# A change to a kernel

A Trainium2 kernel in raw Bass. Each change is traced through the code before it is run; then its result is given, and at the end why.

## The inputs

The reference program's inputs, by name, type and shape:

~~~text
x: float32 [6250, 128]
src: int32 [100000]
dst: int32 [100000]
edge_type_100: int32 [100000]
edge_type_8: int32 [100000]
L0_gnn_relation_embeds: float32 [100, 128]
L0_gnn_mlp_w1: float32 [128, 512]
L0_gnn_mlp_b1: float32 [512]
L0_gnn_mlp_w2: float32 [512, 128]
L0_gnn_mlp_b2: float32 [128]
L0_gnn_c_r: float32 [1, 128]
L0_gnn_W: float32 [128, 128]
L0_gnn_W_r: float32 [128, 128]
L0_gnn_a: float32 [384]
L1_gnn_weight: float32 [8, 128, 128]
L1_gnn_bias: float32 [128]
~~~

## The kernel

This version passes the check below. Parts that the changes do not touch are left out, as marked.

~~~python
from contextlib import ExitStack
import concourse.bass as bass
from concourse import mybir
ALU = mybir.AluOpType
ACT = mybir.ActivationFunctionType
ENG = mybir.EngineType
F32 = mybir.dt.float32
BF16 = mybir.dt.bfloat16
I32 = mybir.dt.int32
ds = bass.ds
P = 128
N, D = 6250, 128
NW = -(-N // P)
LASTN = N - (NW - 1) * P
E = 100000
EP, EC = 125, 800
R = 100
HID = 512
HK = HID // P
R8 = 8
F_DST, F_POS, F_SRC, F_TYPE, F_MSG, NF = 0, 1, 2, 3, 4, 5
C_A3, C_ONE, C_SRC, C_TYPE, ROW = 128, 129, 130, 131, 132
ACC = 130
T_S, TC, TS = 129, 229, 230
# ... lines 25 to 38 stand in the diff
KS = -(-BLOCKS_S // P)
TAIL = P * QB
TWO_PI_A = 6.28125
# ... lines 42 to 48 stand in the diff
        def sb(name, shape, dt=F32):
            return ctx.enter_context(nc.sbuf_tensor(name, shape, dt))
        def sem(name):
            return ctx.enter_context(nc.semaphore(name))
        def dram(name, shape, dt=F32):
            return nc.dram_tensor(name, shape, dt, kind="Internal").ap()
        bank = [ctx.enter_context(nc.psum_tensor(f"bank{i}", [P, 512], F32)) for i in range(8)]
# ... lines 56 to 60 left out
        iota_c = sb("iota_c", [P, P])
        iota_p = sb("iota_p", [P, 1])
        iota_cb = sb("iota_cb", [P, P], BF16)
        ident = sb("ident", [P, P])
# ... lines 65 to 75 stand in the diff
        rec = area[0:EP, 0:EC * NF].rearrange("p (c f) -> p c f", f=NF)
        edge_i = {k: column(n, I32) for n, k in enumerate(("src", "dst", "t100", "t8"))}
        hi_i = column(4, I32)
        hi = {"src": column(5, BF16)[:, 0:EC], "dst": column(5, BF16)[:, EC:2 * EC]}
        mask = column(6, BF16)[:, 0:EC]
        rank = column(7)
# ... lines 82 to 93 stand in the diff
        padded = sb("padded", [P, NW])
        junkw = sb("junkw", [P, NW])
# ... lines 96 to 106 left out
        xs = sb("xs", [P, NW, D])
        stats = sb("stats", [P, NW, 6])
# ... lines 109 to 111 left out
        ln_r = sb("ln_r", [P, NW])
        ln_b = sb("ln_b", [P, NW])
# ... lines 114 to 121 stand in the diff
        wsb = sb("wsb", [P, 2, P])
        emb_sb = sb("emb_sb", [R, D])
# ... lines 124 to 127 left out
        b1_sb = sb("b1_sb", [P, HK])
        b2_sb = sb("b2_sb", [P, 1])
# ... lines 130 to 140 stand in the diff
        rel_a = sb("rel_a", [P, 2, GA])
# ... lines 142 to 148 stand in the diff
        whole = early[:, (HK + 1) * R:(HK + 2) * R]
        oneT_a = sb("oneT_a", [P, 2, CB, P], BF16)
        ring = NW * ACC
        rows_a = area[:, ring:ring + HB * GA * ROW].rearrange("p (h j f) -> p h j f", h=HB, j=GA)
        rows_b = area[:, ring:ring + HB * CB * ROW].rearrange("p (h b q f) -> p h b q f", h=HB, b=GB, q=QB)
        onew_b = area[:, ring + HB * CB * ROW:ring + HB * CB * ROW + 2 * CB * P].rearrange(
            "p (h s e) -> p h s e", h=2, s=CB)
        msg_c = area[:, ring:ring + HC * GC * D].rearrange("p (g j d) -> p g j d", g=HC, j=GC)
        rel_b = sb("rel_b", [P, 2, GB, QB])
        junk_b = sb("junk_b", [P, CB, R], BF16)
        sel_b = sb("sel_b", [P, 2, CB])
# ... lines 160 to 165 stand in the diff
        msg_o = area[:, NW * ACC:NW * ACC + HR * R8 * D].rearrange("p (t c) -> p t c", t=HR)
        edges_in = sem("edges_in")
        weights_in = sem("weights_in")
# ... lines 169 to 171 left out
        vstep = sem("vstep")
        pstep = sem("pstep")
        counted = sem("counted")
# ... lines 175 to 177 left out
        table_out = sem("table_out")
        tables = sem("tables")
# ... lines 180 to 185 stand in the diff
        slot_out = sem("slot_out")
        tails_made = sem("tails_made")
# ... lines 188 to 191 left out
        hid_copied = sem("hid_copied")
        theta_done = sem("theta_done")
# ... lines 194 to 201 stand in the diff
        h_ready = sem("h_ready")
        h_turned = sem("h_turned")
# ... lines 204 to 211 left out
        a_one = [sem(f"a_one{h}") for h in range(2)]
        a_turned = [sem(f"a_turned{h}") for h in range(2)]
        a_oneT = [sem(f"a_oneT{h}") for h in range(2)]
# ... lines 215 to 218 left out
        b_one = [sem(f"b_one{h}") for h in range(2)]
        b_turned = [sem(f"b_turned{h}") for h in range(2)]
# ... lines 221 to 235 stand in the diff
        c_msg = [sem(f"c_msg{g}") for g in range(HC)]
        c_sum = [sem(f"c_sum{g}") for g in range(HC)]
        c_added = [sem(f"c_added{g}") for g in range(HC)]
        x_done = sem("x_done")
        out_done = sem("out_done")
        def entries(engine, side, which, first, count, top):
            _, values = nc.values_load_multi_w_load_instructions(
# ... lines 243 to 247 left out
        def since(eng, s, value):
            if not isinstance(value, int) or value > 0:
                eng.wait_ge(s, value)
        def turns(eng, count):
            def run(body):
                body(0)
                with eng.Fori(1, count) as i:
                    body(i)
            return run
        class Chain:
            def __init__(self, eng, s):
                self.eng, self.s, self.n, self.k = eng, s, 0, 0
            def link(self, ins):
# ... lines 261 to 266 stand in the diff
                    self.first, self.each, self.start = self.n, each, start
                    self.n = self.first + (i - start) * each
            def end(self, count):
                assert self.k == self.each, (self.k, self.each)
                self.n, self.k = self.first + (count - self.start) * self.each, 0
# ... lines 272 to 275 left out
        def _(sp):
# ... lines 277 to 280 left out
            sp.dma_start(wsb[:, 0, :], W).then_inc(weights_in, 16)
            sp.dma_start(wsb[:, 1, :], W_r).then_inc(weights_in, 16)
            sp.dma_start(emb_sb[:, :], emb).then_inc(weights_in, 16)
            sp.dma_start(w1_sb[:, :], w1).then_inc(weights_in, 16)
            sp.dma_start(w2_sb[:, :, :], w2.rearrange("(k p) n -> p k n", p=P)).then_inc(weights_in, 16)
            sp.dma_start(w8_sb[:, :, :], w8.rearrange("r p n -> p r n")).then_inc(weights_in, 16)
            with nc.allow_non_contiguous_dma(reason="short vectors turned onto the partitions"):
                sp.dma_start(b1_sb[:, :], b1.rearrange("(k p) -> p k", p=P)).then_inc(weights_in, 16)
# ... lines 289 to 304 stand in the diff
                sp.dma_start(tabi_d[s].rearrange("t (p k) -> p t k", p=P), wo_i[:, :, 0:k]).then_inc(table_out, 16)
                sp.wait_ge(table_out, 32 * (n + 1))
                sp.dma_start(tab_i[s][:, :], tabi_d[s]).then_inc(tables, 16)
                sp.dma_start(tab_w[s][:, :], tabw_d[s].rearrange("(o c) -> o c", o=1).to_broadcast([P, P * k])).then_inc(tables, 16)
            sp.wait_ge(tables, 64)
            sp.wait_ge(tails_out, 32)
            sp.wait_ge(recs_out, 1)
            @turns(sp, TURNS_A)
            def _(i):
                for k in range(HB):
                    since(sp, a_idx[k], i)
                    o = entries(ENG.SP, "d", 0, (i * HB + k) * GA, GA, E)
                    for j in range(GA):
                        sp.dma_start(rec_a[:, k, j, :], rec_d[ds(o[j], P), :]).then_inc(a_rec[k], 16)
            for k in range(HB):
                sp.wait_ge(a_sent[k], 16 * GA * TURNS_A)
            def load_rows(i, k):
                since(sp, b_sum[k], i)
                o = entries(ENG.SP, "s", 0, (i * HB + k) * GB, GB, E)
                for b in range(GB):
                    sp.dma_start(rows_b[:, k, b, :, :], rows_d[ds(o[b], P * QB), :].rearrange(
                        "(p q) f -> p q f", q=QB)).then_inc(b_rows[k], 16)
            @turns(sp, TURNS_B)
            def _(i):
                for k in range(HB):
                    load_rows(i, k)
            load_rows(TURNS_B, 0)
            msg_v = msg_d.rearrange("(w p r) d -> p w (r d)", p=P, r=R8)
# ... lines 333 to 340 stand in the diff
                for g in range(HC):
                    since(sp, c_msg[g], 16 * GC * i)
                    since(sp, c_one[g], i)
                    o = entries(ENG.SP, "d", 0, i * (GC * HC) + g * GC, GC, E)
                    for j in range(GC):
                        sp.dma_start(rec_c[:, g, j, :], rec_d[ds(o[j], P), :]).then_inc(c_rec[g], 16)
            sp.wait_ge(x_done, 1)
            sp.dma_start(out[0:(NW - 1) * P, :].rearrange("(w p) d -> p w d", p=P), xs[:, 0:NW - 1, :]).then_inc(out_done, 16)
# ... lines 349 to 351 left out
        def _(pool):
            steps = Chain(pool, pstep)
# ... lines 354 to 368 left out
                    nc.gpsimd.tensor_tensor(pos["src"][:, :], pos["src"][:, :], part[t % 2][:, :], ALU.add).then_inc(part_added, 1)
# ... lines 370 to 374 left out
            with pool.If(unsorted):
                pool.wait_ge(posd_made, 1)
                with pool.Fori(0, EC) as c:
                    nc.gpsimd.tensor_copy(idx_slot[:, :], pos_i[:, ds(c, 1)])
                    nc.gpsimd.tensor_copy(rec_slot[:, :], rec[:, ds(c, 1), :].rearrange("p c f -> p (c f)")).then_inc(pstep, 1)
                    pool.wait_ge(pstep, steps.k + 1 + c)
                    pool.sem_inc(held, 1)
# ... lines 382 to 385 left out
                    pool.sem_inc(held, 1)
            with pool.Else():
# ... lines 388 to 395 stand in the diff
                    pool.wait_ge(a_idx[k], i + 1)
                    pool.wait_ge(a_rows[k], i + 1)
                    pool.sem_inc(held, 1)
                    for j in range(GA):
                        nc.gpsimd.indirect_dma_start(
                            out=rows_d[0:E, :], out_offset=bass.IndirectOffsetOnAxis(ap=idx_a[:, k, j:j + 1], axis=0),
                            in_=rows_a[:, k, j, :], in_offset=None, bounds_check=E - 1,
                            oob_is_err=False).then_inc(a_sent[k], 16)
            @turns(pool, TURNS_B)
            def _(i):
                for k in range(HB):
                    p, n = k % 2, 2 * i + k // 2
# ... lines 408 to 416 stand in the diff
                for g in range(HC):
                    pool.wait_ge(c_rec[g], 16 * GC * (i + 1))
                    since(pool, c_sum[g], i)
                    pool.sem_inc(held, 1)
                    for j in range(GC):
                        nc.gpsimd.indirect_dma_start(
                            out=msg_c[:, g, j, :], out_offset=None, in_=msg_d[:, :],
                            in_offset=bass.IndirectOffsetOnAxis(ap=rec_c[:, g, j, F_MSG:F_MSG + 1].bitcast(I32), axis=0),
                            bounds_check=NW * P * R8 - 1, oob_is_err=False).then_inc(c_msg[g], 16)
        @block.vector
        def _(dve):
            v = nc.vector
            steps = Chain(dve, vstep)
# ... lines 430 to 454 stand in the diff
            link(v.tensor_reduce(falls[:, 0:1], mask[:, 0:EC - 1], mybir.AxisListType.X, ALU.add))
            link(v.tensor_scalar(nexthi[0:EP - 1, :], nexthi[0:EP - 1, :], 7, None, ALU.arith_shift_right))
# ... lines 457 to 469 stand in the diff
                link(v.tensor_tensor_scan(upto[k][:, :], tot[k][:, :], tot[k][:, :], 0.0, ALU.add, ALU.bypass))
                link(v.tensor_tensor(junkw[:, :], upto[k][:, :], tot[k][:, :], ALU.subtract))
                link(v.tensor_tensor(base[k][:, :], bank[n][0:EP, 64:64 + NW], junkw[0:EP, :], ALU.add))
            v.tensor_scalar(unsorted_i[:, :], bank[0][0:1, 128:129], 1.0, None, ALU.min).then_inc(flag_i, 1)
            for n, (s, k, size, kk, off) in enumerate((("d", "dst", P, KD, 0), ("s", "src", P * QB, KS, KD))):
# ... lines 475 to 481 left out
                for c in range(kk):
                    number = chunk_no[:, off + c:off + c + 1]
                    link(v.tensor_scalar(junkw[:, :], cumblk[:, :], number, 0.0, ALU.is_le, ALU.add,
                                         accum_out=wcol[:, c:c + 1]))
# ... lines 486 to 507 left out
            def norm(n):
# ... lines 509 to 514 left out
                v.tensor_scalar(ln_v[:, :], ln_v[:, :], 1e-5, None, ALU.add).then_inc(var_ready, 1)
                dve.wait_ge(std_ready, n)
# ... lines 517 to 538 stand in the diff
                                    ALU.subtract).then_inc(rest_mid, 1)
                def lower(t):
                    dve.wait_ge(mid, i * HR + t + 1)
                    v.tensor_tensor(part_of_table(i * HR + t, 2), rest[:, t, 0:TC], part_of_table(i * HR + t, 1),
                                    ALU.subtract).then_inc(low, 1)
# ... lines 544 to 554 stand in the diff
            dve.wait_ge(part_added, NW)
            v.tensor_copy(rec[:, :, F_POS], pos["src"][:, :])
            v.tensor_copy(rec[:, :, F_SRC], edge_i["src"][:, :])
            v.tensor_copy(rec[:, :, F_TYPE], edge_i["t100"][:, :])
            v.scalar_tensor_tensor(rec[:, :, F_MSG].bitcast(I32), edge_i["src"][:, :], float(R8), edge_i["t8"][:, :],
                                   ALU.mult, ALU.add).then_inc(recs_made, 1)
            dve.wait_ge(flag_i, 1)
# ... lines 562 to 567 stand in the diff
                            lambda: v.tensor_tensor_scan(rank[:, :], mask[:, :], mask[:, :], base["dst"][:, ds(b, 1)],
                                                         ALU.add, ALU.max),
                            lambda: v.tensor_tensor(part[0][:, :], mask[:, :], rank[:, :], ALU.mult),
                            lambda: v.tensor_tensor(pos["dst"][:, :], pos["dst"][:, :], part[0][:, :], ALU.add))):
                        make().then_inc(posd_step, 1)
                        dve.wait_ge(posd_step, 4 * b + t + 1)
                v.tensor_copy(pos_i[:, :], pos["dst"][:, :]).then_inc(posd_made, 1)
            dve.wait_ge(tables, 64)
            @turns(dve, TURNS_A)
            def _(i):
                steps.turn(i, 3 * HB)
                for k in range(HB):
                    p, n = k % 2, 2 * i + k // 2
                    dve.wait_ge(a_rec[k], 16 * GA * (i + 1))
                    link(v.tensor_tensor(rel_a[:, p, :], rec_a[:, k, :, F_DST],
                                         tab_w["d"][:, ds((i * HB + k) * GA, GA)], ALU.subtract))
                    since(dve, a_turned[p], n)
                    for j in range(GA):
                        last = v.tensor_scalar(one_a[:, p, j, :], iota_cb[:, :], rel_a[:, p, j:j + 1], None, ALU.is_equal)
                    last.then_inc(a_one[p], 1)
                    link(v.scalar_tensor_tensor(q_a[:, p, :], rel_a[:, p, :], -127.0, rel_a[:, p, :], ALU.add, ALU.mult))
                    link(v.tensor_scalar(m_a[:, p, :], q_a[:, p, :], 0.0, OUT, ALU.is_gt, ALU.mult))
                    since(dve, a_sent[k], 16 * GA * i)
                    v.tensor_copy(rows_a[:, k, :, C_SRC:ROW], rec_a[:, k, :, F_SRC:F_TYPE + 1])
                    v.tensor_tensor(idx_a[:, k, :], m_a[:, p, :], rec_a[:, k, :, F_POS], ALU.add).then_inc(a_idx[k], 1)
            steps.end(TURNS_A)
            def one_hot(i, k):
                p, n = k % 2, 2 * i + k // 2
                dve.wait_ge(b_rows[k], 16 * GB * (i + 1))
# ... lines 597 to 610 stand in the diff
                                                  ALU.is_equal, ALU.mult, accum_out=sel_b[:, p, s:s + 1])
# ... lines 612 to 619 stand in the diff
                since(dve, b_added[(k - 1) % 2], 2 * i + (k + 1) // 2)
                for b in range(GB):
                    here = acc[:, ds(w[b], 1), :].rearrange("p o c -> p (o c)")
                    ins = v.tensor_tensor(here, here, bank[6 + k % 2][:, b * ACC:(b + 1) * ACC], ALU.add)
                    if b < GB - 1:
                        link(ins)
                ins.then_inc(b_added[k % 2], 1)
# ... lines 627 to 633 stand in the diff
                    if k:
                        add_sums(i, k - 1)
                    elif not isinstance(i, int):
                        add_sums(i - 1, HB - 1)
# ... lines 638 to 640 left out
            link(v.tensor_scalar(ln_d[:, :], acc[:, :, C_ONE], 0.0, 1e-12, ALU.is_equal, ALU.mult))
            link(v.tensor_tensor(ln_d[:, :], ln_d[:, :], acc[:, :, C_ONE], ALU.add))
# ... lines 643 to 659 stand in the diff
            def _(i):
                for t in range(HR + 1):
                    if t < HR:
                        dve.wait_ge(h_turned, NW + i * HR + t + 1)
                        v.tensor_copy(hT[:, t, :], bank[t % 2][:, 0:P]).then_inc(hT_ready, 1)
# ... lines 665 to 672 stand in the diff
                for g in range(HC):
                    dve.wait_ge(c_rec[g], 16 * GC * (i + 1))
# ... lines 675 to 677 left out
                    for j in range(GC):
                        last = v.tensor_scalar(one_c[:, g, j, :], iota_c[:, :], rel_c[:, g, j:j + 1], None, ALU.is_equal)
                    last.then_inc(c_one[g], 1)
                for g in range(HC):
# ... lines 682 to 686 left out
                    v.sem_inc(c_added[g], 1)
            steps.end(TURNS_C)
            v.sem_inc(x_done, 1)
# ... lines 690 to 695 stand in the diff
            for k in range(HK):
                s.activation(hidT[:, k, :], bank[5][:, k * R:(k + 1) * R], ACT.Relu, bias=b1_sb[:, k:k + 1])
            s.copy(wa[:, :], bank[6][:, 0:3]).then_inc(hid_copied, 1)
            act.wait_ge(angle, 1)
            s.activation(whole[:, :], th[:, :], ACT.Sin).then_inc(cosine, 1)
            def norm_turn(n, t, i):
                since(act, h_turned, (n - 1) * NW + i * HR)
                w = i * HR + t
                s.activation(h_t[:, t, :], xs[:, ds(w, 1), :].rearrange("p o d -> p (o d)"), ACT.Relu,
                             bias=ln_b[:, ds(w, 1)], scale=ln_r[:, ds(w, 1)]).then_inc(h_ready, 1)
# ... lines 706 to 709 left out
            def _(i):
                for t in range(HR):
                    norm_turn(1, t, i)
                for t in range(HR + 2):
                    if t < HR:
                        act.wait_ge(h_turned, i * HR + t + 1)
                        s.copy(hT[:, t, :], bank[t % 2][:, 0:P]).then_inc(hT_ready, 1)
                    if 1 <= t <= HR:
                        act.wait_ge(dense, i * HR + t)
                        s.copy(part_of_table(i * HR + t - 1, 0), bank[2 + (t - 1) % 4][:, 0:TC]).then_inc(high, 1)
                    if t >= 2:
                        act.wait_ge(rest_mid, i * HR + t - 1)
                        s.copy(part_of_table(i * HR + t - 2, 1), rest[:, t - 2, 0:TC]).then_inc(mid, 1)
# ... lines 723 to 729 left out
            def _(i):
                for pair in range(0, HB, 2):
                    for k in (pair, pair + 1):
                        copy_turned(a_turned, a_got, a_oneT, k % 2, 2 * i + k // 2, GA)
                    for k in (pair, pair + 1):
                        p, n = k % 2, 2 * i + k // 2
# ... lines 736 to 743 stand in the diff
            def _(i):
# ... lines 745 to 757 stand in the diff
            @turns(act, NW // HR)
            def _(i):
# ... lines 760 to 768 stand in the diff
            def mm(o, l, r, start=True, stop=True):
                return t_.matmul(o, l, r, start=start, stop=stop)
            pe.wait_ge(consts, 2)
            pe.wait_ge(weights_in, 16 * 11)
            t_.transpose(bank[4][:, 0:P], wsb[:, 0, :], ident[:, :])
            t_.transpose(bank[4][:, P:2 * P], wsb[:, 1, :], ident[:, :])
            t_.transpose(bank[4][:, 2 * P:2 * P + R], emb_sb[:, :], ident[0:R, 0:R]).then_inc(weightsT, 1)
# ... lines 776 to 799 left out
            def _(i):
                for t in range(HR + 1):
                    if t < HR:
                        turn_features(1, i, t)
                    if t >= 1:
                        pe.wait_ge(hT_ready, i * HR + t)
                        since(pe, rest_mid, i * HR + max(t - 4, 0))
                        to = bank[2 + (t - 1) % 4][:, 0:TC]
                        mm(to, hT[:, t - 1, :], rhs1[:, 0:TC], True, False)
# ... lines 809 to 825 stand in the diff
                        pe.wait_ge(a_oneT[p], n + 1)
# ... lines 827 to 833 stand in the diff
                        last.then_inc(a_got[p], 1)
            def src_scores(i, k):
                p, n = k % 2, 2 * i + k // 2
                w = entries(ENG.PE, "s", 1, (i * HB + k) * GB, GB, NW - 1)
                pe.wait_ge(b_oneT[p], n + 1)
                since(pe, b_lr[p], n)
                for j in range(CB):
                    to = bank[2 + 2 * p + j // 4][:, (j % 4) * R:(j % 4 + 1) * R]
                    for c in range(3):
                        last = mm(to, oneT_a[:, p, j, :],
                                  table[:, ds(w[j // QB], 1), c, T_S:TC].rearrange("p o c -> p (o c)"), c == 0, c == 2)
# ... lines 845 to 858 stand in the diff
                    src_scores(i, k)
                    if k:
# ... lines 861 to 871 stand in the diff
                    if t < HR:
# ... lines 873 to 886 stand in the diff
                    pe.wait_ge(c_one[g], i + 1)
                    pe.wait_ge(c_msg[g], 16 * GC * (i + 1))
                    since(pe, c_added[g], i)
                    for j in range(GC):
                        last = mm(bank[g][:, j * D:(j + 1) * D], one_c[:, g, j, :], msg_c[:, g, j, :])
                    last.then_inc(c_sum[g], 1)
# ... lines 893 to 910 left out
~~~

## The check

Each version is built for the chip and then run in the instruction-level simulator with its race detector on. The run must end, and the outputs must be finite and agree with the reference within bounds. A version can fail by a data race, a semaphore race, a deadlock, NaN or inf, wrong values, a read of memory that it has not written, or a refusal by the build. The simulator fills memory that was never written with NaN and refuses most reads of bytes that still belong to an earlier tile.

## Change 1, to the kernel above

~~~diff
--- before.py
+++ after.py
@@ -25,14 +25,14 @@
 FAR = 1.0e6
 OUT = 1048576.0
 HB = 4
-GA = 6
+GA = 4
 TURNS_A = -(-(-(-E // P) + NW) // (HB * GA))
 CHUNKS_D = TURNS_A * HB * GA
 QB, GB = 4, 2
 CB = QB * GB
 TURNS_B = -(-(-(-E // (P * QB)) + NW) // (HB * GB))
 BLOCKS_S = TURNS_B * HB * GB + GB
-GC, HC = 4, 3
+GC, HC = 4, 4
 TURNS_C = CHUNKS_D // (GC * HC)
 assert TURNS_C * GC * HC == CHUNKS_D
 KD = -(-CHUNKS_D // P)
@@ -42,7 +42,7 @@
 TWO_PI_B = 0.0019350051879882812
 TWO_PI_C = 6.283185307179586 - TWO_PI_A - TWO_PI_B
 PI = 3.1415925
-EXP_TOP = -88.7225
+TOP = 3.4028234e38
 ROUND = 12582912.0
 def build(nc, x, src, dst, t100, t8, emb, w1, b1, w2, b2, c_r, W, W_r, a, w8, bias, out):
     with ExitStack() as ctx:
@@ -65,11 +65,10 @@
         identb = sb("identb", [P, P], BF16)
         before = sb("before", [P, P])
         ones = sb("ones", [P, P])
-        ones3 = sb("ones3", [3, P], BF16)
         far = sb("far", [P, QB * ROW])
         farrec = sb("farrec", [P, QB * NF])
         chunk_no = sb("chunk_no", [P, KD + KS])
-        area = sb("area", [P, EC * (NF + 13)])
+        area = sb("area", [P, EC * (NF + 13) + 16])
         def column(n, dt=F32):
             view = area[0:EP, EC * (NF + n):EC * (NF + n + 1)]
             return view if dt == F32 else view.bitcast(dt)
@@ -82,12 +81,15 @@
         part = [column(8), column(9)]
         pos = {"src": column(10), "dst": column(11)}
         pos_i = column(12, I32)
+        unread = [column(n, BF16)[:, f:f + EC] for n in (7, 8, 9, 12) for f in (0, EC)]
         nexthi = sb("nexthi", [EP, 1], I32)
         nexthif = sb("nexthif", [EP, 1])
         cnt = {k: sb(f"cnt_{k}", [EP, NW]) for k in ("src", "dst")}
         tot = {k: sb(f"tot_{k}", [P, NW]) for k in ("src", "dst")}
         upto = {k: sb(f"upto_{k}", [P, NW]) for k in ("src", "dst")}
         base = {k: sb(f"base_{k}", [EP, NW]) for k in ("src", "dst")}
+        signs = sb("signs", [EP, NW + 1])
+        halves = sb("halves", [EP, NW])
         nblk = sb("nblk", [P, NW])
         nblk_i = sb("nblk_i", [P, NW], I32)
         cumblk = sb("cumblk", [P, NW])
@@ -114,8 +116,9 @@
         HR = 7
         h_t = sb("h_t", [P, HR, D])
         hT = sb("hT", [P, HR, P])
-        rest = area[:, 0:HR * TS].rearrange("p (t c) -> p t c", t=HR)
+        rest = area[:, EC * (NF + 11):EC * (NF + 11) + HR * TS].rearrange("p (t c) -> p t c", t=HR)
         table = sb("table", [P, NW, 3, TS], BF16)
+        signs_out = table[0:EP, :, :, :].rearrange("p w k c -> p (w k c)")[:, 0:HR * EC].rearrange("p (t c) -> p t c", t=HR)
         acc = area[:, 0:NW * ACC].rearrange("p (w c) -> p w c", c=ACC)
         rinv = sb("rinv", [P, NW])
         ez = area[:, NW * ACC:NW * ACC + HR * D].rearrange("p (t c) -> p t c", t=HR)
@@ -130,11 +133,10 @@
         cr_sb = sb("cr_sb", [P, 1])
         a_sb = sb("a_sb", [P, 3])
         w8_sb = sb("w8_sb", [P, R8, P])
-        bias_sb = sb("bias_sb", [1, P])
-        bias3 = sb("bias3", [1, 3, P], BF16)
-        biasr = sb("biasr", [1, 2, P])
-        biasm = sb("biasm", [3, R8, P], BF16)
+        bias_sb = sb("bias_sb", [P, P])
         wa = sb("wa", [P, 3])
+        xn = area[:, NW * ACC + HR * D:NW * ACC + 2 * HR * D].rearrange("p (t c) -> p t c", t=HR)
+        xn_stats = sb("xn_stats", [P, HR, 6])
         rhs1 = sb("rhs1", [P, TS])
         crow = sb("crow", [1, TS])
         rec_a = sb("rec_a", [P, HB, GA, NF])
@@ -142,7 +144,7 @@
         q_a = sb("q_a", [P, 2, GA])
         m_a = sb("m_a", [P, 2, GA])
         idx_a = sb("idx_a", [P, HB, GA], I32)
-        one_a = sb("one_a", [P, 2, CB, P], BF16)
+        one_a = sb("one_a", [P, HB, CB, P], BF16)
         early = one_a[:, :, :, :].rearrange("p h s e -> p (h s e)").bitcast(F32)
         hidT = early[:, 0:HK * R].rearrange("p (k r) -> p k r", k=HK)
         th = early[:, HK * R:(HK + 1) * R]
@@ -160,6 +162,7 @@
         sc_b = sb("sc_b", [P, 2, CB])
         lr_b = sb("lr_b", [P, 2, CB])
         wg_b = sb("wg_b", [P, 2, CB])
+        cap_b = sb("cap_b", [P, 2, CB])
         rec_c = sb("rec_c", [P, HC, GC, NF])
         rel_c = sb("rel_c", [P, HC, GC])
         one_c = onehots[:, :].rearrange("p (g j e) -> p g j e", g=HC, j=GC)
@@ -180,6 +183,10 @@
         recs_made = sem("recs_made")
         posd_made = sem("posd_made")
         posd_step = sem("posd_step")
+        posd_cleared = sem("posd_cleared")
+        signs_made = sem("signs_made")
+        halves_made = sem("halves_made")
+        hi_made = sem("hi_made")
         part_made = sem("part_made")
         part_added = sem("part_added")
         recs_out = sem("recs_out")
@@ -194,8 +201,6 @@
         angle = sem("angle")
         cosine = sem("cosine")
         rhs_ready = sem("rhs_ready")
-        bias_split = sem("bias_split")
-        bias_in = sem("bias_in")
         var_ready = sem("var_ready")
         std_ready = sem("std_ready")
         ln_ready = sem("ln_ready")
@@ -221,15 +226,20 @@
         b_oneT = [sem(f"b_oneT{h}") for h in range(2)]
         b_got = [sem(f"b_got{h}") for h in range(2)]
         b_lr = [sem(f"b_lr{h}") for h in range(2)]
+        b_cap = [sem(f"b_cap{h}") for h in range(2)]
         b_wg = [sem(f"b_wg{h}") for h in range(2)]
         held = sem("held")
-        b_onew = [sem(f"b_onew{h}") for h in range(2)]
+        b_onew = [sem(f"b_onew{h}") for h in range(HB)]
         b_sum = [sem(f"b_sum{h}") for h in range(HB)]
         b_added = [sem(f"b_added{h}") for h in range(2)]
         z_ready = sem("z_ready")
         z_exp = sem("z_exp")
+        z_down = sem("z_down")
+        x_new = sem("x_new")
+        x_kept = sem("x_kept")
         msg_done = sem("msg_done")
-        msg_half = [sem("msg_half0"), sem("msg_half1")]
+        msg_sum = sem("msg_sum")
+        msg_ready = sem("msg_ready")
         msg_out = sem("msg_out")
         c_rec = [sem(f"c_rec{g}") for g in range(HC)]
         c_one = [sem(f"c_one{g}") for g in range(HC)]
@@ -261,6 +271,12 @@
                 ins.then_inc(self.s, 1)
                 self.k += 1
                 self.eng.wait_ge(self.s, self.n + self.k)
+            def put(self, ins):
+                ins.then_inc(self.s, 1)
+                self.k += 1
+                return self.n + self.k
+            def after(self, value):
+                self.eng.wait_ge(self.s, value)
             def turn(self, i, each, start=1):
                 self.n, self.k = self.n + self.k, 0
                 if not isinstance(i, int):
@@ -289,16 +305,13 @@
                 sp.dma_start(b2_sb[:, :], b2.rearrange("(p o) -> p o", o=1)).then_inc(weights_in, 16)
                 sp.dma_start(cr_sb[:, :], c_r.rearrange("o p -> p o")).then_inc(weights_in, 16)
                 sp.dma_start(a_sb[:, :], a.rearrange("(k p) -> p k", p=P)).then_inc(weights_in, 16)
-            sp.dma_start(bias_sb[:, :], bias.rearrange("(o n) -> o n", o=1)).then_inc(weights_in, 16)
+            sp.dma_start(bias_sb[:, :], bias.rearrange("(o n) -> o n", o=1).to_broadcast([P, P])).then_inc(weights_in, 16)
             sp.dma_start(xs[:, 0:NW - 1, :], x[0:(NW - 1) * P, :].rearrange("(w p) d -> p w d", p=P)).then_inc(x_in, 16)
             sp.wait_ge(consts, 1)
             sp.dma_start(xs[0:LASTN, NW - 1, :], x[(NW - 1) * P:N, :]).then_inc(x_in, 16)
             sp.wait_ge(tails_made, 1)
             sp.dma_start(rows_d[E:E + TAIL, :].rearrange("(p q) f -> p (q f)", p=P), far[:, :]).then_inc(tails_out, 16)
             sp.dma_start(rec_d[E:E + TAIL, :].rearrange("(p q) f -> p (q f)", p=P), farrec[:, :]).then_inc(tails_out, 16)
-            sp.wait_ge(bias_split, 1)
-            for k in range(3):
-                sp.dma_start(biasm[k:k + 1, :, :], bias3[0:1, k:k + 1, :].to_broadcast([1, R8, P])).then_inc(bias_in, 16)
             for n, (s, k) in enumerate((("d", KD), ("s", KS))):
                 sp.wait_ge(table_made, n + 1)
                 sp.dma_start(tabw_d[s].rearrange("(p k) -> p k", p=P), w128[:, 0:k]).then_inc(table_out, 16)
@@ -333,8 +346,7 @@
             @turns(sp, NW // HR)
             def _(i):
                 for t in range(HR):
-                    sp.wait_ge(msg_half[0], i * HR + t + 1)
-                    sp.wait_ge(msg_half[1], i * HR + t + 1)
+                    sp.wait_ge(msg_ready, i * HR + t + 1)
                     sp.dma_start(msg_v[:, ds(i * HR + t, 1), :], msg_o[:, t:t + 1, :]).then_inc(msg_out, 16)
             @turns(sp, TURNS_C)
             def _(i):
@@ -388,8 +400,8 @@
                 pool.dma_start(rec_d[0:E, :].rearrange("(p c) f -> p (c f)", p=EP),
                                rec[:, :, :].rearrange("p c f -> p (c f)")).then_inc(slot_out, 16)
                 pool.wait_ge(slot_out, 16)
-            nc.gpsimd.memset(rows_a[:, :, :, C_ONE], 1.0)
-            nc.gpsimd.memset(acc[:, :, :], 0.0).then_inc(recs_out, 1)
+            nc.gpsimd.memset(rows_a[:, :, :, C_ONE], 1.0).then_inc(recs_out, 1)
+            nc.gpsimd.memset(acc[:, :, :], 0.0)
             @turns(pool, TURNS_A)
             def _(i):
                 for k in range(HB):
@@ -408,9 +420,12 @@
                     slot, used = before2(k, i)
                     since(pool, b_sum[slot], used)
                     pool.wait_ge(b_wg[p], n + 1)
-                    nc.gpsimd.tensor_tensor(onew_b[:, p, :, :], one_a[:, p, :, :],
-                                            wg_b[:, p, :].unsqueeze(2).to_broadcast([P, CB, P]),
-                                            ALU.mult).then_inc(b_onew[p], 1)
+                    pool.sem_inc(held, 1)
+                    nc.gpsimd.tensor_scalar(cap_b[:, p, :], wg_b[:, p, :], TOP, None, ALU.min).then_inc(b_cap[p], 1)
+                    pool.wait_ge(b_cap[p], n + 1)
+                    nc.gpsimd.tensor_tensor(onew_b[:, p, :, :], one_a[:, k, :, :],
+                                            cap_b[:, p, :].unsqueeze(2).to_broadcast([P, CB, P]),
+                                            ALU.mult).then_inc(b_onew[k], 1)
             pool.wait_ge(msg_out, 16 * NW)
             @turns(pool, TURNS_C)
             def _(i):
@@ -430,25 +445,20 @@
             link = steps.link
             v.memset(xs[:, NW - 1, :], 0.0).then_inc(consts, 1)
             v.memset(ones[:, :], 1.0)
-            v.memset(ones3[:, :], 1.0)
             v.memset(crow[:, :], 0.0)
             v.memset(rhs1[:, TC:TS], 0.0)
-            v.memset(pos["dst"][:, :], -1.0)
+            v.memset(signs[:, NW:NW + 1], -float(EC))
             link(v.memset(falls[:, :], 0.0))
             dve.wait_ge(iotas, 4)
+            v.tensor_scalar(halves[:, :], iota_c[0:EP, 0:NW], -1.0, 0.5, ALU.mult, ALU.add).then_inc(halves_made, 1)
             v.tensor_scalar(before[:, :], iota_c[:, :], iota_p[:, 0:1], None, ALU.is_gt)
             v.tensor_scalar(ident[:, :], iota_c[:, :], iota_p[:, 0:1], None, ALU.is_equal)
             v.tensor_scalar(identb[:, :], iota_c[:, :], iota_p[:, 0:1], None, ALU.is_equal)
             v.tensor_copy(iota_cb[:, :], iota_c[:, :]).then_inc(consts, 1)
-            dve.wait_ge(weights_in, 16 * 11)
-            link(v.tensor_copy(bias3[:, 0, :], bias_sb[:, :]))
-            link(v.tensor_tensor(biasr[:, 0, :], bias_sb[:, :], bias3[:, 0, :], ALU.subtract))
-            link(v.tensor_copy(bias3[:, 1, :], biasr[:, 0, :]))
-            link(v.tensor_tensor(biasr[:, 1, :], biasr[:, 0, :], bias3[:, 1, :], ALU.subtract))
-            v.tensor_copy(bias3[:, 2, :], biasr[:, 1, :]).then_inc(bias_split, 1)
             dve.wait_ge(edges_in, 16 * 5)
             link(v.tensor_scalar(hi_i[:, :], edge_i["dst"][:, :], 7, None, ALU.arith_shift_right))
-            link(v.tensor_copy(hi["dst"][:, :], hi_i[:, :]))
+            v.tensor_copy(hi["dst"][:, :], hi_i[:, :]).then_inc(hi_made, 1)
+            dve.wait_ge(hi_made, 1)
             link(v.tensor_scalar(hi_i[:, :], edge_i["src"][:, :], 7, None, ALU.arith_shift_right))
             link(v.tensor_copy(hi["src"][:, :], hi_i[:, :]))
             link(v.tensor_tensor(mask[:, 0:EC - 1], hi["dst"][:, 0:EC - 1], hi["dst"][:, 1:EC], ALU.is_gt))
@@ -457,13 +467,16 @@
             link(v.tensor_copy(nexthif[0:EP - 1, :], nexthi[0:EP - 1, :]))
             link(v.tensor_tensor(falls[0:EP - 1, 1:2], hi["dst"][0:EP - 1, EC - 1:EC], nexthif[0:EP - 1, :], ALU.is_gt))
             link(v.tensor_tensor(fall[:, :], falls[:, 0:1], falls[:, 1:2], ALU.add))
-            for k in ("dst", "src"):
-                with dve.Fori(0, NW) as b:
-                    steps.turn(b, 1, 0)
-                    link(v.tensor_scalar(mask[:, :], hi[k][:, :], iota_c[0:EP, ds(b, 1)], 0.0, ALU.is_equal, ALU.add,
-                                         accum_out=cnt[k][:, ds(b, 1)]))
-                steps.end(NW)
-            v.sem_inc(counted, 1)
+            with dve.Fori(0, NW // HR) as i:
+                steps.turn(i, 1, 0)
+                for t in range(HR):
+                    last = v.tensor_scalar(unread[t], hi["src"][:, :], iota_c[0:EP, ds(i * HR + t, 1)], 0.0,
+                                           ALU.is_equal, ALU.add, accum_out=cnt["src"][:, ds(i * HR + t, 1)])
+                link(last)
+            steps.end(NW // HR)
+            dve.wait_ge(signs_made, NW // HR)
+            link(v.tensor_tensor(cnt["dst"][:, :], signs[:, 0:NW], signs[:, 1:NW + 1], ALU.subtract))
+            v.tensor_scalar(cnt["dst"][:, :], cnt["dst"][:, :], 0.5, None, ALU.mult).then_inc(counted, 1)
             dve.wait_ge(totals, 1)
             for n, k in enumerate(("dst", "src")):
                 link(v.tensor_copy(tot[k][:, :], bank[n][:, 0:NW]))
@@ -517,22 +530,27 @@
                 link(v.reciprocal(ln_r[:, :], ln_d[:, :]))
                 v.scalar_tensor_tensor(ln_b[:, :], ln_m[:, :], -0.5, ln_r[:, :], ALU.mult, ALU.mult).then_inc(ln_ready, 1)
             dve.wait_ge(x_in, 32)
-            with dve.Fori(0, NW) as w:
-                steps.turn(w, 1, 0)
-                link(v.bn_stats(stats[:, ds(w, 1), :].rearrange("p o s -> p (o s)"),
-                                xs[:, ds(w, 1), :].rearrange("p o d -> p (o d)")))
-            steps.end(NW)
+            with dve.Fori(0, NW // HR) as i:
+                steps.turn(i, 1, 0)
+                for t in range(HR):
+                    last = v.bn_stats(stats[:, ds(i * HR + t, 1), :].rearrange("p o s -> p (o s)"),
+                                      xs[:, ds(i * HR + t, 1), :].rearrange("p o d -> p (o d)"))
+                link(last)
+            steps.end(NW // HR)
             norm(1)
             @turns(dve, NW // HR)
             def _(i):
-                def place(t):
-                    b = i * HR + t
-                    link(v.tensor_scalar(mask[:, :], hi["src"][:, :], iota_c[0:EP, ds(b, 1)], None, ALU.is_equal))
-                    link(v.tensor_tensor_scan(rank[:, :], mask[:, :], mask[:, :], base["src"][:, ds(b, 1)],
-                                              ALU.add, ALU.max))
+                def mark(t):
+                    return steps.put(v.tensor_scalar(mask[:, :], hi["src"][:, :], iota_c[0:EP, ds(i * HR + t, 1)], None,
+                                                     ALU.is_equal))
+                def scan(t, marked):
+                    steps.after(marked)
+                    return steps.put(v.tensor_tensor_scan(rank[:, :], mask[:, :], mask[:, :],
+                                                          base["src"][:, ds(i * HR + t, 1)], ALU.add, ALU.max))
+                def pick(t, scanned):
                     since(dve, part_added, i * HR + max(t - 1, 0))
+                    steps.after(scanned)
                     v.tensor_tensor(part[t % 2][:, :], mask[:, :], rank[:, :], ALU.mult).then_inc(part_made, 1)
-                    dve.wait_ge(part_made, b + 1)
                 def middle(t):
                     dve.wait_ge(high, i * HR + t + 1)
                     v.tensor_tensor(rest[:, t, 0:TC], bank[2 + t % 4][:, 0:TC], part_of_table(i * HR + t, 0),
@@ -544,11 +562,16 @@
                 steps.turn(i, 2 * HR)
                 for t in range(HR + 2):
                     if t < HR:
-                        place(t)
+                        since(dve, part_made, i * HR + t)
+                        marked = mark(t)
                     if 1 <= t <= HR:
                         middle(t - 1)
+                    if t < HR:
+                        scanned = scan(t, marked)
                     if t >= 2:
                         lower(t - 2)
+                    if t < HR:
+                        pick(t, scanned)
             steps.end(NW // HR)
             dve.wait_ge(low, NW)
             v.tensor_copy(rec[:, :, F_DST], edge_i["dst"][:, :])
@@ -562,6 +585,8 @@
             unsorted = nc.values_load(unsorted_i[0:1, 0:1], engines=[ENG.DVE], min_val=0, max_val=1,
                                       skip_runtime_bounds_check_because="the flag is clamped to 0..1")
             with dve.If(unsorted):
+                v.memset(pos["dst"][:, :], -1.0).then_inc(posd_cleared, 1)
+                dve.wait_ge(posd_cleared, 1)
                 with dve.Fori(0, NW) as b:
                     for t, make in enumerate((
                             lambda: v.tensor_scalar(mask[:, :], hi["dst"][:, :], iota_c[0:EP, ds(b, 1)], None, ALU.is_equal),
@@ -597,14 +622,15 @@
                 link(v.tensor_tensor(rel_b[:, p, :, :], rows_b[:, k, :, :, C_SRC],
                                      tab_w["s"][:, ds((i * HB + k) * GB, GB)].unsqueeze(2).to_broadcast([P, GB, QB]),
                                      ALU.subtract))
-                since(dve, b_onew[p], n)
+                since(dve, b_onew[k], i)
                 for s in range(CB):
-                    last = v.tensor_scalar(one_a[:, p, s, :], iota_cb[:, :], rel_b[:, p, s // QB, s % QB:s % QB + 1],
+                    last = v.tensor_scalar(one_a[:, k, s, :], iota_cb[:, :], rel_b[:, p, s // QB, s % QB:s % QB + 1],
                                            None, ALU.is_equal)
                 last.then_inc(b_one[p], 1)
             def score(i, k):
                 p, n = k % 2, 2 * i + k // 2
                 dve.wait_ge(b_got[p], n + 1)
+                since(dve, b_wg[p], n)
                 for s in range(CB):
                     last = v.scalar_tensor_tensor(junk_b[:, s, :], iota_c[:, 0:R], rows_b[:, k, s // QB, s % QB, C_TYPE:ROW],
                                                   bank[2 + 2 * p + s // 4][:, (s % 4) * R:(s % 4 + 1) * R],
@@ -612,8 +638,7 @@
                 link(last)
                 link(v.tensor_tensor(sc_b[:, p, :], sel_b[:, p, :],
                                      rows_b[:, k, :, :, C_A3].rearrange("p b q -> p (b q)"), ALU.add))
-                link(v.scalar_tensor_tensor(lr_b[:, p, :], sc_b[:, p, :], 0.2, sc_b[:, p, :], ALU.mult, ALU.max))
-                v.tensor_scalar(lr_b[:, p, :], lr_b[:, p, :], EXP_TOP, None, ALU.max).then_inc(b_lr[p], 1)
+                v.scalar_tensor_tensor(lr_b[:, p, :], sc_b[:, p, :], 0.2, sc_b[:, p, :], ALU.mult, ALU.max).then_inc(b_lr[p], 1)
             def add_sums(i, k):
                 w = entries(ENG.DVE, "s", 1, (i * HB + k) * GB, GB, NW - 1)
                 dve.wait_ge(b_sum[k], i + 1)
@@ -627,7 +652,7 @@
             one_hot(0, 0)
             @turns(dve, TURNS_B)
             def _(i):
-                steps.turn(i, HB * (3 + GB))
+                steps.turn(i, HB * (2 + GB))
                 for k in range(HB):
                     one_hot(i + (k + 1) // HB, (k + 1) % HB)
                     score(i, k)
@@ -643,17 +668,20 @@
             link(v.reciprocal(rinv[:, :], ln_d[:, :]))
             @turns(dve, NW // HR)
             def _(i):
-                steps.turn(i, 3 + HR)
-                z = acc[:, ds(i * HR, HR), 0:D]
-                xw = xs[:, ds(i * HR, HR), :]
-                link(v.tensor_tensor(z, z, rinv[:, ds(i * HR, HR)].unsqueeze(2).to_broadcast([P, HR, D]), ALU.mult))
-                v.tensor_scalar(ez[:, :, :], z, 0.0, None, ALU.min).then_inc(z_ready, 1)
-                link(v.scalar_tensor_tensor(xw, z, 0.0, xw, ALU.max, ALU.add))
+                steps.turn(i, 4)
+                w = ds(i * HR, HR)
+                z, xw = acc[:, w, 0:D], xs[:, w, :]
+                link(v.tensor_tensor(z, z, rinv[:, w].unsqueeze(2).to_broadcast([P, HR, D]), ALU.mult))
+                v.sem_inc(z_ready, 1)
+                since(dve, x_kept, i)
+                link(v.scalar_tensor_tensor(xn[:, :, :], z, 0.0, xw, ALU.max, ALU.add))
                 dve.wait_ge(z_exp, i + 1)
-                link(v.scalar_tensor_tensor(xw, ez[:, :, :], -1.0, xw, ALU.add, ALU.add))
+                link(v.scalar_tensor_tensor(xn[:, :, :], ez[:, :, :], -1.0, xn[:, :, :], ALU.add, ALU.add))
+                v.sem_inc(x_new, 1)
                 for t in range(HR):
-                    link(v.bn_stats(stats[:, ds(i * HR + t, 1), :].rearrange("p o s -> p (o s)"),
-                                    xs[:, ds(i * HR + t, 1), :].rearrange("p o d -> p (o d)")))
+                    last = v.bn_stats(xn_stats[:, t, :], xn[:, t, :])
+                link(last)
+                v.tensor_copy(stats[:, w, :], xn_stats[:, :, :])
             steps.end(NW // HR)
             norm(2)
             @turns(dve, NW // HR)
@@ -665,8 +693,12 @@
                     if t >= 1:
                         dve.wait_ge(msg_done, i * HR + t)
                         since(dve, msg_out, 16 * HR * i)
-                        v.tensor_scalar(msg_o[:, t - 1, 512:1024], bank[3 + 2 * ((t - 1) % 3)][:, :], 0.0, None,
-                                        ALU.max).then_inc(msg_half[1], 1)
+                        for c in range(2):
+                            last = v.tensor_tensor(
+                                msg_o[:, t - 1, c * 512:(c + 1) * 512].rearrange("p (r d) -> p r d", d=D),
+                                bank[2 + 2 * ((t - 1) % 3) + c][:, :].rearrange("p (r d) -> p r d", d=D),
+                                bias_sb[:, :].unsqueeze(1).to_broadcast([P, 4, D]), ALU.add)
+                        last.then_inc(msg_sum, 1)
             @turns(dve, TURNS_C)
             def _(i):
                 steps.turn(i, HC * (1 + GC))
@@ -690,6 +722,15 @@
         @block.scalar
         def _(act):
             s = nc.scalar
+            act.wait_ge(halves_made, 1)
+            act.wait_ge(hi_made, 1)
+            @turns(act, NW // HR)
+            def _(i):
+                since(act, signs_made, i)
+                for t in range(HR):
+                    last = s.activation(signs_out[:, t, :], hi["dst"][:, :], ACT.Sign, bias=halves[:, ds(i * HR + t, 1)],
+                                        accum_out=signs[:, ds(i * HR + t, 1)])
+                last.then_inc(signs_made, 1)
             act.wait_ge(weightsT, 1)
             s.copy(wT[:, :], bank[4][:, 0:2 * P + R]).then_inc(wT_copied, 1)
             act.wait_ge(hid_done, 1)
@@ -736,8 +777,8 @@
                         act.wait_ge(a_got[p], n + 1)
                         since(act, a_sent[k], 16 * GA * i)
                         for b in range(2):
-                            last = s.copy(rows_a[:, k, 3 * b:3 * b + 3, 0:T_S],
-                                          bank[2 + 2 * p + b][:, 0:3 * T_S].rearrange("p (j c) -> p j c", j=3))
+                            last = s.copy(rows_a[:, k, 2 * b:2 * b + 2, 0:T_S],
+                                          bank[2 + 2 * p + b][:, 0:2 * T_S].rearrange("p (j c) -> p j c", j=2))
                         last.then_inc(a_rows[k], 1)
             copy_turned(b_turned, b_got, b_oneT, 0, 0, CB)
             @turns(act, TURNS_B)
@@ -745,13 +786,18 @@
                 for k in range(HB):
                     p, n = k % 2, 2 * i + k // 2
                     act.wait_ge(b_lr[p], n + 1)
-                    since(act, b_onew[p], n)
+                    since(act, b_cap[p], n)
                     s.activation(wg_b[:, p, :], lr_b[:, p, :], ACT.Exp, scale=-1.0).then_inc(b_wg[p], 1)
                     copy_turned(b_turned, b_got, b_oneT, (k + 1) % 2, 2 * i + (k + 1) // 2, CB)
             @turns(act, NW // HR)
             def _(i):
                 act.wait_ge(z_ready, i + 1)
-                s.activation(ez[:, :, :], ez[:, :, :], ACT.Exp).then_inc(z_exp, 1)
+                since(act, x_new, i)
+                s.activation(ez[:, :, :], acc[:, ds(i * HR, HR), 0:D], ACT.Relu, scale=-1.0).then_inc(z_down, 1)
+                act.wait_ge(z_down, i + 1)
+                s.activation(ez[:, :, :], ez[:, :, :], ACT.Exp, scale=-1.0).then_inc(z_exp, 1)
+                act.wait_ge(x_new, i + 1)
+                s.copy(xs[:, ds(i * HR, HR), :], xn[:, :, :]).then_inc(x_kept, 1)
             act.wait_ge(var_ready, 2)
             s.activation(ln_d[:, :], ln_v[:, :], ACT.Sqrt).then_inc(std_ready, 1)
             act.wait_ge(ln_ready, 2)
@@ -760,9 +806,8 @@
                 for t in range(HR):
                     norm_turn(2, t, i)
                 for t in range(HR):
-                    act.wait_ge(msg_done, i * HR + t + 1)
-                    since(act, msg_out, 16 * HR * i)
-                    s.activation(msg_o[:, t, 0:512], bank[2 + 2 * (t % 3)][:, :], ACT.Relu).then_inc(msg_half[0], 1)
+                    act.wait_ge(msg_sum, i * HR + t + 1)
+                    s.activation(msg_o[:, t, :], msg_o[:, t, :], ACT.Relu).then_inc(msg_ready, 1)
         @block.tensor
         def _(pe):
             t_ = nc.tensor
@@ -809,17 +854,17 @@
                         mm(to, ones[0:1, :], crow[:, 0:TC], False, True).then_inc(dense, 1)
             pe.wait_ge(low, NW)
             pe.wait_ge(tables, 64)
-            def turn_one_hot(one, ready, turned, p, n, chunks):
+            def turn_one_hot(one, ready, turned, slot, p, n, chunks):
                 pe.wait_ge(one[p], n + 1)
                 since(pe, ready[p], n)
                 for j in range(chunks):
-                    last = t_.transpose(bank[p][:, :].bitcast(BF16)[:, j * P:(j + 1) * P], one_a[:, p, j, :], identb[:, :])
+                    last = t_.transpose(bank[p][:, :].bitcast(BF16)[:, j * P:(j + 1) * P], one_a[:, slot, j, :], identb[:, :])
                 last.then_inc(turned[p], 1)
             @turns(pe, TURNS_A)
             def _(i):
                 for pair in range(0, HB, 2):
                     for k in (pair, pair + 1):
-                        turn_one_hot(a_one, a_oneT, a_turned, k % 2, 2 * i + k // 2, GA)
+                        turn_one_hot(a_one, a_oneT, a_turned, k % 2, k % 2, 2 * i + k // 2, GA)
                     for k in (pair, pair + 1):
                         p, n = k % 2, 2 * i + k // 2
                         w = entries(ENG.PE, "d", 1, (i * HB + k) * GA, GA, NW - 1)
@@ -827,7 +872,7 @@
                         slot, used = before2(k, i)
                         since(pe, a_rows[slot], used)
                         for j in range(GA):
-                            to = bank[2 + 2 * p + j // 3][:, (j % 3) * T_S:(j % 3 + 1) * T_S]
+                            to = bank[2 + 2 * p + j // 2][:, (j % 2) * T_S:(j % 2 + 1) * T_S]
                             for c in range(3):
                                 last = mm(to, oneT_a[:, p, j, :], table[:, ds(w[j], 1), c, 0:T_S].rearrange(
                                     "p o c -> p (o c)"), c == 0, c == 2)
@@ -845,14 +890,14 @@
                 last.then_inc(b_got[p], 1)
             def weighted_sums(i, k):
                 p, n = k % 2, 2 * i + k // 2
-                pe.wait_ge(b_onew[p], n + 1)
+                pe.wait_ge(b_onew[k], i + 1)
                 since(pe, b_added[p], n)
                 for b in range(GB):
                     for q in range(QB):
                         last = mm(bank[6 + p][:, b * ACC:(b + 1) * ACC], onew_b[:, p, b * QB + q, :],
                                   rows_b[:, k, b, q, 0:ACC], q == 0, q == QB - 1)
                 last.then_inc(b_sum[k], 1)
-            turn_one_hot(b_one, b_oneT, b_turned, 0, 0, CB)
+            turn_one_hot(b_one, b_oneT, b_turned, 0, 0, 0, CB)
             @turns(pe, TURNS_B)
             def _(i):
                 for k in range(HB):
@@ -861,11 +906,9 @@
                         weighted_sums(i, k - 1)
                     elif not isinstance(i, int):
                         weighted_sums(i - 1, HB - 1)
-                    turn_one_hot(b_one, b_oneT, b_turned, (k + 1) % 2, 2 * i + (k + 1) // 2, CB)
+                    turn_one_hot(b_one, b_oneT, b_turned, (k + 1) % HB, (k + 1) % 2, 2 * i + (k + 1) // 2, CB)
             weighted_sums(TURNS_B - 1, HB - 1)
-            pe.wait_ge(bias_in, 16 * 3)
             w8v = w8_sb[:, :, :].rearrange("p r n -> p (r n)")
-            bmv = biasm[:, :, :].rearrange("k r n -> k (r n)")
             @turns(pe, NW // HR)
             def _(i):
                 for t in range(HR + 1):
@@ -873,14 +916,11 @@
                         turn_features(2, i, t)
                     if t >= 1:
                         pe.wait_ge(hT_ready, NW + i * HR + t)
+                        since(pe, msg_sum, i * HR + max(t - 3, 0))
                         for c in range(2):
-                            since(pe, msg_half[c], i * HR + max(t - 3, 0))
-                            to = bank[2 + 2 * ((t - 1) % 3) + c][:, :]
-                            mm(to, hT[:, t - 1, :], w8v[:, c * 512:(c + 1) * 512], True, False)
-                            last = mm(to, ones3[:, :], bmv[:, c * 512:(c + 1) * 512], False, True)
+                            last = mm(bank[2 + 2 * ((t - 1) % 3) + c][:, :], hT[:, t - 1, :], w8v[:, c * 512:(c + 1) * 512])
                         last.then_inc(msg_done, 1)
-            pe.wait_ge(msg_half[0], NW)
-            pe.wait_ge(msg_half[1], NW)
+            pe.wait_ge(msg_sum, NW)
             @turns(pe, TURNS_C)
             def _(i):
                 for g in range(HC):
~~~

### Trace

1. Hunks in order.
- Constants: GA 6→4, HC 3→4, EXP_TOP replaced by TOP.
- Buffers: ones3, bias3, biasr, biasm go. area grows by 16 words. unread, signs, halves, signs_out, xn, xn_stats, cap_b are new. rest moves to word 12800. one_a has HB slots. bias_sb is broadcast.
- Semaphores: posd_cleared, signs_made, halves_made, hi_made, b_cap, z_down, x_new, x_kept, msg_sum, msg_ready. b_onew is per k.
- Chain gains put and after.
- SP: bias split copies go; message store waits msg_ready.
- Pool: recs_out moves to the C_ONE memset, with the acc memset after it; the cap step.
- DVE: count loops, batched bn_stats, place split into mark/scan/pick, posd memset inside the If, B-phase slots, the ELU phase via xn, the message add.
- ACT: Sign loop, rows_a halves, Relu/Exp, xs copy, message Relu.
- PE: slot argument, bank split j//2, bias matmuls gone.

2. Sizes. NW = 49 and ceil(E/P) = 782, so TURNS_A = ceil(831/16) = 52, CHUNKS_D = 832 and TURNS_C = 52; the assertion holds. KD = 7. Per partition, one_a gains 4096 B, while ones3 (256), bias3 (768), biasr (1024) and biasm (2048) free 4096 B. The other growth is small, except that `onehots` is defined in left-out lines and must hold 16·128 words; its size is not visible. Phase A matmuls use 2·129 = 258 columns of each bank, which fits.

3. area holds 14416 words. rest is 12800..14410, inside it. It covers pos["dst"] (12800..13600) and pos_i (13600..14400). Does anything live there during the table phase? The -1 memset of pos["dst"] now sits in the If, after `dve.wait_ge(low, NW)`, and posd_cleared orders it before use. unread uses columns 7, 8, 9 and 12 before rank, part and rest are written. xn is 7266..8162 and msg_c ends at 8418. All fit.

4. Sign counting. halves = 0.5 - b, and S_b = (#hi≥b) - (#hi<b), so (S_b - S_{b+1})/2 is the count. The last column is -EC = S_49, which is right. ACT waits halves_made and hi_made; DVE raises both before it waits signs_made, so no cycle arises. signs_out uses 5600 of table's 33810 elements. DVE touches table only after `dve.wait_ge(signs_made, NW // HR)`, and later ACT writes follow ACT's wait for angle, which DVE raises after that wait. The Chain link after the subtract orders it before the multiply that raises counted.

5. Removed waits. DVE no longer waits weights_in early. bias_sb is read only after msg_done, which comes from PE after `pe.wait_ge(weights_in, 16 * 11)`. The weight loads still number the same in the changed line.

6. place split, t = 0: mark, scan after marked, pick after scanned. At t = 1, `since(dve, part_made, i * HR + t)` waits for one finished pick before mask is rewritten. part[t%2] is guarded by part_added at t-1, as it must be. Two puts per t give 2·HR. rest slot 0 in turn 1 is rewritten after its ACT reader: the DVE lower waited mid for it.

7. Pool acc memset after recs_out. Is it ordered before add_sums? SP may start loading rec_a, which is outside acc. The first acc access by DVE follows b_sum, which follows b_onew from a later Pool tensor_tensor. The Trainium skill's GPSIMD page says each Q7 core finishes its share of one instruction before the next and completion joins all eight; hence b_onew implies the memset has ended. C_ONE is complete at recs_out.

8. B phase. `since(dve, b_onew[k], i)` guards one_a[k]: for k = 3 the call is one_hot(i+1, 0), needing b_onew[0] ≥ i+1, which Pool raises after score(i, 0), already issued. PE's transpose of that slot precedes b_got, b_lr, b_wg and b_onew. The lr_b rewrite is guarded by b_wg[p] ≥ n, the wg_b rewrite by b_cap[p] ≥ n, and onew_b by b_sum[slot]. Pool waits b_cap[p] ≥ n+1 before reading cap_b. Links per k: one in one_hot, two in score, GB-1 = 1 in add_sums, total 4 = 2+GB. Exp may reach inf only for lr below about -88.7, and min TOP caps it only after the Exp has written it; nothing printed shows such a score.

9. A→B edge: one_hot(0,0) waits b_rows[0], which SP loads only after all a_sent; those follow the last PE transposes. The extra rows_b[0] load is awaited by the last one_hot, before xn and ez reuse that region.

10. ELU phase, turn 0. z is linked, z_ready = 1; ACT writes ez = relu(-z), waits z_down, writes exp(-ez). DVE forms max(z,0)+x, waits z_exp, adds ez-1, raises x_new. ACT copies xn to xs and raises x_kept. Turn 1 waits x_kept ≥ 1 before writing xn, and ACT waits x_new ≥ 1 before writing ez. Links: 4, matching `steps.turn(i, 4)`. The last xs copy precedes the Sqrt on ACT's FIFO, whose std_ready returns through ln_ready, so norm_turn reads finished xs.

11. Statistics of that phase. `link(last)` completes the seven bn_stats into xn_stats. Then `v.tensor_copy(stats[:, w, :], xn_stats[:, :, :])` has neither then_inc nor link. For turns 0..5 the next turn's linked multiply, later on the same engine, covers it. In turn 6 nothing comes after: `steps.end(NW // HR)` only does Python arithmetic, then `norm(2)` starts. Does norm hold a wait on that copy? It cannot, since the copy increments nothing; only a wait on a later DVE instruction or an explicit drain could cover it. norm's first lines are left out, but its job is to turn stats into ln_m and ln_v, so its opening instruction would be expected to read stats[:, 42:49]. The earlier form linked every bn_stats for this reason, and norm(1) is still preceded by a link. The Trainium skill's VectorE page says the DRAIN does not make a same-engine read after write safe. This read has no order after the last copy.

12. Message phase. msg_sum reaches one per t after both halves. PE at t = 4 waits msg_sum ≥ 1 before reusing bank 2, and at turn 1, t = 1 waits ≥ 7. Each tensor_tensor has one PSUM input. ACT's Relu waits msg_sum; SP waits msg_ready; DVE rewrites msg_o after msg_out ≥ 112·i. In phase C banks 2 and 3 are free after `pe.wait_ge(msg_sum, NW)`.

13. Weighing. Deadlock, counts, space and formulas show no fault in the printed lines. The unlinked stats copy before norm(2) is met on every schedule, as the missing order is static. The remaining doubt lies in the left-out start of norm. The forecast is a data race on stats, between the last tensor_copy and norm's first read.

Verdict before the run: it fails with a data race (chance of passing: 14 in 100).

### Result

The version failed with a data race.

~~~text
RaceCondition: Single-core race (core 0)
READ(stats) without proper synchronization with prior op WRITE(stats) which is DVE instruction #5004, but this READ is only synchronized with DVE instructions through #5003.
Prior Instruction I-2890 : DVE TensorCopy out=[dt.float32@stats_set:R[DVE_tmp_2895][[294, 128], [1, 42]]] in=[dt.float32@xn_stats_set:[[42, 128], [1, 42]]] 
Current Instruction I-2899 : DVE TensorTensor out=[dt.float32@ln_d_set:[[49, 128], [1, 49]]] in=[dt.float32@stats_set+1:[[294, 128], [6, 49]], dt.float32@stats_set+4:[[294, 128], [6, 49]]] op=AluOpType.subtract  update:S[vstep]++1
  Fil
~~~

## Trying a fix

Step 11 found it. The message's WRITE, DVE instruction #5004 (I-2890), copies columns 42 to 48 of `stats` in turn 6. READ I-2899 subtracts into `ln_d`, synchronized only through #5003. The text is cut after "Fil". A link on the copy supplies the missing order.

~~~diff
--- before.py
+++ after.py
@@ -669,5 +669,5 @@
             @turns(dve, NW // HR)
             def _(i):
-                steps.turn(i, 4)
+                steps.turn(i, 5)
                 w = ds(i * HR, HR)
                 z, xw = acc[:, w, 0:D], xs[:, w, :]
@@ -682,5 +682,5 @@
                     last = v.bn_stats(xn_stats[:, t, :], xn[:, t, :])
                 link(last)
-                v.tensor_copy(stats[:, w, :], xn_stats[:, :, :])
+                link(v.tensor_copy(stats[:, w, :], xn_stats[:, :, :]))
             steps.end(NW // HR)
             norm(2)
~~~

Each turn now waits for its copy, so `norm(2)` starts after #5004 has finished, and the next turn's writes to `xn_stats` follow the copy's read. The links per turn become five, matching `steps.turn(i, 5)` and the assertion in `end`. No storage or cross-engine wait is added. The remaining risk is a fault in the message phase or phase C, hidden until now; their printed waits and bank counts look sound. Chance of passing: 87 in 100.

The patched version passed the check.

The run confirms that the linked copy and the count of five close the race, and that no further fault showed in the check; the patched version was not run on a chip. The patch cures the fault and keeps the batch through `xn_stats`. In turns 0 to 5 its wait is more than the order of `stats` needs, since the link on the next turn's multiply already covered the copy; only the last turn lacked an order.

## Why change 1 failed

The deciding rule comes from the Trainium skill's VectorE page: the DRAIN does not make a same-engine read after write safe, and stale reads were measured with no semaphore between two consecutive operations. Before the change, each `bn_stats` wrote `stats` directly inside a `link`, so the wait before `norm(2)` covered the last write. A chip could normalise the last windows with stale statistics.

The trace in hindsight. The forecast was right, by the real cause. Step 11 decided it: it found that the copy "has neither then_inc nor link", that a later linked operation covers turns 0 to 5, and that turn 6 has none. It rested on a guess about left-out lines, that the opening of `norm` reads `stats`; the message settles it. Step 2 left the size of `onehots` open; the patched version passed with that allocation untouched, so it closes for the check. Step 10's count of four links matches the failing code, and the repair makes it five.

To carry over. When per-item linked writes are replaced by a batch that ends in a new copy, check that a wait before the first reader after the loop covers the copy, through the copy's own increment or that of a later instruction on the same engine whose completion implies the copy's. Test the last turn separately, because a later turn's link may hide the gap in all the others.
